# A change to a kernel

A Trainium2 kernel in raw Bass. Each change is traced through the code before it is run; then its result is given, and at the end why.

## The inputs

From the reference program:

~~~python
kernel_name = 'mk_vit_tower_d2_tok_img512_r4_66d335'
~~~

The reference program's inputs, by name, type and shape:

~~~text
x: float32 [8, 32, 32, 29]
L0_tok_W: float32 [29, 128]
L0_attn_Wq: float32 [128, 128]
L0_attn_bq: float32 [128]
L0_attn_Wk: float32 [128, 128]
L0_attn_bk: float32 [128]
L0_attn_Wv: float32 [128, 128]
L0_attn_bv: float32 [128]
L0_attn_Wo: float32 [128, 128]
L0_attn_bo: float32 [128]
L0_attn_gamma: float32 [128]
L0_attn_beta: float32 [128]
L0_ffn_attn_w: float32 [128, 1]
L0_ffn_attn_b: float32 [1]
L0_ffn_gate_w: float32 [128, 8]
L0_ffn_gate_b: float32 [8]
L0_ffn_w1: float32 [8, 128, 512]
L0_ffn_b1: float32 [8, 512]
L0_ffn_w2: float32 [8, 512, 128]
L0_ffn_b2: float32 [8, 128]
L1_attn_W_qkv: float32 [128, 384]
L1_attn_b_qkv: float32 [384]
L1_attn_W_proj: float32 [128, 128]
L1_attn_b_proj: float32 [128]
L1_ffn_Wr: float32 [128, 8]
L1_ffn_W1: float32 [8, 128, 512]
L1_ffn_b1: float32 [8, 512]
L1_ffn_W2: float32 [8, 512, 128]
L1_ffn_b2: float32 [8, 128]
~~~

## The kernel

This version passes the check below. Parts that the changes do not touch are left out, as marked.

~~~python
from contextlib import ExitStack
import concourse.bass as bass
from concourse import mybir
F32 = mybir.dt.float32
F32R = mybir.dt.float32r
BF16 = mybir.dt.bfloat16
I32 = mybir.dt.int32
U32 = mybir.dt.uint32
ALU = mybir.AluOpType
ACT = mybir.ActivationFunctionType
AX = mybir.AxisListType.X
P = 128
EPS = 1e-5
CH = 512
TPC = CH // P
ROW = P + 2
LIMIT = 60.0
class Tally:
    def __init__(self, start, parity=0):
        self.start, self.count, self.parity = start, 0, parity
    def next(self):
        self.count += 1
        return self.start + self.count
    def buffer(self):
        return (self.parity + self.count + 1) % 2
    def ends(self, count):
        assert self.count == count, (self.count, count)
class Core:
    def __init__(self, nc, ctx, tag):
        self.nc, self.ctx, self.tag = nc, ctx, tag
    def sb(self, name, shape, dt=F32):
        return self.ctx.enter_context(self.nc.sbuf_tensor(f"{self.tag}_{name}", shape, dt))
    def ps(self, name, shape):
        return self.ctx.enter_context(self.nc.psum_tensor(f"{self.tag}_{name}", shape, F32))
    def sem(self, name):
        return self.ctx.enter_context(self.nc.semaphore(f"{self.tag}_{name}"))
def split_f32r(nc, eng, hi, lo, src):
    nc.vector.tensor_copy(hi, src)
    eng.drain()
# ... lines 40 to 44 left out
def normalise(nc, dve, src, dst, stat, mv, veps, rs, var_done, rs_done, n, tiles=TPC):
# ... lines 46 to 51 left out
    nc.vector.tensor_scalar(veps[:, :], mv[:, :, 1], EPS, None, ALU.add).then_inc(var_done, 1)
    dve.wait_ge(rs_done, n)
    for i in range(tiles):
        last = nc.vector.tensor_scalar(dst(i), src(i), mv[:, i, 0:1], rs[:, i:i + 1], ALU.subtract, ALU.mult)
    return last
def moments(nc, dve, src, stat, mv, veps, var_done, tiles=TPC):
    for i in range(tiles):
        nc.vector.bn_stats(stat[:, i, :], src(i))
    dve.drain()
    for i in range(tiles):
        nc.vector.bn_aggr(mv[:, i, :], stat[:, i, :])
    dve.drain()
    nc.vector.tensor_scalar(veps[:, :], mv[:, :, 1], EPS, None, ALU.add).then_inc(var_done, 1)
def standardise(nc, src, dst, mv, rs, tiles=TPC):
# ... lines 66 to 71 stand in the diff
    KT = NH
    F = ins["xT"].shape[0]
    CPB = S // CH
    SCALE = float(DH) ** -0.5
# ... lines 76 to 82 stand in the diff
    UPP = 2 * KT
    BPP = UPP // 2
    assert T == NH == 8 and DH == 16 and CPB == 2
# ... lines 86 to 102 stand in the diff
        ks = [c.sb(f"ks{p}", [P, KT, HP * P], F32R) for p in range(2)]
        v = [c.sb(f"v{p}", [P, T, KT, 32]) for p in range(2)]
        n0 = [c.sb(f"n0{p}", [P, T, D]) for p in range(2)]
        xt = [c.sb(f"xt{p}", [F, S]) for p in range(2)]
# ... lines 107 to 121 left out
        most2, bound2, unsafe = c.sb("most2", [1, 2]), c.sb("bound2", [1, 1]), c.sb("unsafe", [1, 1], I32)
        parts = [c.sb(f"parts{p}", [D, 2, 2, HALF], F32R) for p in range(2)]
        stat_e, mv_e, veps_e, rs_e = c.sb("stat_e", [P, TPC, 6]), c.sb("mv_e", [P, TPC, 2]), c.sb("veps_e", [P, TPC]), c.sb("rs_e", [P, TPC])
        stat_f, mv_f, veps_f, rs_f = c.sb("stat_f", [P, TPC, 6]), c.sb("mv_f", [P, TPC, 2]), c.sb("veps_f", [P, TPC]), c.sb("rs_f", [P, TPC])
# ... lines 126 to 168 stand in the diff
        @block.sync
# ... lines 170 to 191 stand in the diff
            for i, n in enumerate(("Wq", "Wk", "Wv", "Wo")):
                sp.dma_start(w_raw[:, i, :], ins[n]).then_inc(w_in, 16)
            for i, n in enumerate(("bq", "bk")):
                sp.dma_start(bcol[:, i:i + 1], ins[n].rearrange("(d o) -> d o", o=1)).then_inc(w_in, 16)
            sp.dma_start(pieces_f[:, :], ins["pieces"]).then_inc(w_in, 16)
            for i, n in enumerate(("bv", "bo", "gamma", "beta", "attn_w")):
                sp.dma_start(brow[:, i, :], ins[n].rearrange("(o d) -> o d", o=1).broadcast_to([P, D])).then_inc(w_in, 16)
# ... lines 199 to 209 stand in the diff
                pool.wait_ge(var_e, b * CPB + (ch + 1))
                nc.gpsimd.tensor_tensor(rs_e[:, :], veps_e[:, :], half[:, 0:TPC], ALU.pow).then_inc(root_e, 1)
            def root_finish(b, half_, second):
                pool.wait_ge(var_f, b * 4 + (half_ * 2 + second + 1))
                nc.gpsimd.tensor_tensor(rs_f[:, :], veps_f[:, :], half[:, 0:TPC], ALU.pow).then_inc(root_f, 1)
            def embed_step(kind, ch, b):
                if kind == "E":
                    root_embed(b, ch)
                elif kind in ("q", "k"):
                    i = "qk".index(kind)
                    pool.wait_ge((qf_done, kf_done)[i], b * CPB + (ch + 1))
                    nc.gpsimd.tensor_tensor(sq[i][ch][:, :], qf[i][ch][:, :], qf[i][ch][:, :], ALU.mult).then_inc(sq_done, 1)
            def stream(b, half_):
                rows = [brow[:, i:i + 1, :].broadcast_to([P, TPC, D]) for i in (2, 3)]
                r = res[half_][:, :, :]
                tiles = bass.ds(b * T + half_ * TPC, TPC)
                pool.wait_ge(normal_done, b * 2 + (half_ + 1))
                nc.gpsimd.tensor_tensor(r, r, rows[0], ALU.mult)
                pool.drain()
                nc.gpsimd.tensor_tensor(r, r, rows[1], ALU.add)
                pool.drain()
                nc.gpsimd.tensor_tensor(H[:, tiles, :], H[:, tiles, :], r, ALU.add).then_inc(stream_done, 1)
            def finish(part, b, half_):
                if part == "add_bias":
                    root_finish(b, half_, 0)
                elif part == "normal":
                    stream(b, half_)
                elif part == "moments":
                    root_finish(b, half_, 1)
            def batch(b, par, prior, more):
                for m in range(BURSTS):
# ... lines 241 to 253 stand in the diff
                pool.drain()
                pool.sem_inc(cleared, 2)
# ... lines 256 to 266 stand in the diff
                for u in range(UNITS):
                    act.wait_ge(qk_done, b * UNITS + (u + 1))
                    act.wait_ge(pv_done, b * UNITS + (u + 1))
                    nc.scalar.activation(probs[u % NPR][:, :], psS[score_buffer(u)][:, :, :].rearrange("p a n -> p (a n)"),
                                         ACT.Exp).then_inc(exp_done, 1)
            act.sem_inc(kparts_out, 16)
            act.wait_ge(cleared, 2)
            for ch in range(CPB):
                redistribute(act, 0, 0, 1, ch)
            rounds(batch)
        @block.tensor
        def _(pe):
            def embed_step(kind, ch, b, par, ps):
                n = b * CPB + (ch + 1)
                if kind == "E":
# ... lines 282 to 285 left out
                    last.then_inc(emb_ps, 1)
# ... lines 287 to 291 left out
                elif kind in ("q", "k"):
                    pe.wait_ge(nt_done, n)
                    hi, lo, done = (wq_hi, wq_lo, q_ps) if kind == "q" else (wk_hi, wk_lo, k_ps)
                    product(nc, ps, hi[:, :], lo[:, :], nT_hi[ch][:, :], nT_lo[ch][:, :]).then_inc(done, 1)
# ... lines 296 to 305 left out
                    last.then_inc(v_ps, 1)
            def keys(b, par, h, kt, rows):
                hp, p = divmod(h, 2)
                return ks[par][64 * p:64 * p + rows, kt, hp * P:(hp + 1) * P]
# ... lines 310 to 316 stand in the diff
                        hp, p = divmod(h, 2)
                        rows, cols = slice(64 * p, 64 * p + KQ), slice(hp * P, (hp + 1) * P)
                        pe.wait_ge(pre_max, j * T + (b * (T * KT) + h + 1))
                        for a in range(2):
                            last = nc.tensor.matmul(psS[FREE[h % 2]][:, a, :], stage[rows, cols], ks[par][rows, 4 * a:4 * a + 4, cols],
                                                    start=True, stop=True)
                        last.then_inc(pre_qk, 1)
                pe.wait_ge(pre_max, (b + 1) * (T * KT) + 2)
                if read:
                    pe.wait_ge(psA_free, read)
                nc.tensor.transpose(psA[:, 0:P], negmax[:, :, :, :].rearrange("p q j h -> p (q j h)"), ident[:, :]).then_inc(gt_ps, 1)
                pe.wait_ge(gparts_done, b + 1)
            def rescue(b, par, read):
                pe.wait_ge(unsafe_done, b + 1)
                pe.sem_inc(waited, 1)
                with pe.If(pe.value_load(unsafe[0:1, 0:1], min_val=0, max_val=1)):
                    maximum(b, par, read)
# ... lines 334 to 342 stand in the diff
                    last = nc.tensor.matmul(psS[score_buffer(u)][:, p, :], ks[par][64 * p:64 * p + KG, kt, hp * P:(hp + 1) * P],
                                            queries(par, hp, p, a), start=True, stop=True)
                last.then_inc(qk_done, 1)
            def weigh(b, par, u):
                hp, rest = divmod(u, UPP)
                a, kt = divmod(rest, KT)
                if rest == 0:
                    pe.wait_ge(o_evac, b * HP + (hp + 1))
                for g in range(4):
                    p, cc = divmod(g, 2)
                    cols = p * CH + cc * HALF
# ... lines 354 to 371 stand in the diff
            def batch(b, par, prior, more):
                uses = psA_uses(b, prior)
                for m in range(BURSTS):
                    pe.wait_ge(exp_done, b * UNITS + (2 * m + 2))
                    if more and m == RESCUE:
                        rescue(b + 1, 1 - par, uses.next())
                        uses.count -= 1
# ... lines 379 to 394 stand in the diff
                if (kind, ch) == ("T", 0):
                    pe.wait_ge(wsplit, 1)
                if (kind, ch) == ("v", 0):
                    rescue(0, 0, 0)
                embed_step(kind, ch, 0, 0, FIRST_PS[kind, ch])
            pe.wait_ge(cleared, 2)
            for u in range(3):
# ... lines 402 to 411 stand in the diff
            dve.sem_inc(pre_qk, 1)
            dve.sem_inc(pre_max, 2)
            nc.vector.memset(worst[:, :, :], 0.0)
            nc.vector.memset(negmax[:, :, :, :], 0.0)
            def embed_read(kind, ch, b, par, ps, free):
                n = b * CPB + (ch + 1)
                dve.drain()
                if kind == "E":
                    dve.wait_ge(emb_ps, n)
                    read = nc.vector.tensor_tensor(H[:, bass.ds(b * T + ch * TPC, TPC), :], ps.rearrange("p (i d) -> p i d", d=D),
                                                   pe_tab[:, ch * TPC:(ch + 1) * TPC, :], ALU.add)
                elif kind == "T":
# ... lines 424 to 432 left out
                else:
                    dve.wait_ge(v_ps, n)
                    if b < 2 and ch == 0:
                        dve.wait_ge(cleared, (2, 4)[b])
                    read = nc.vector.tensor_tensor(v[par][:, ch * TPC:(ch + 1) * TPC, :, 0:DH], ps.rearrange("p (i j d) -> p i j d", j=KT, d=DH),
                                                   brow[:, 0:1, :].rearrange("p o (j d) -> p o j d", d=DH).broadcast_to([P, TPC, KT, DH]),
                                                   ALU.add)
                if free:
                    read.then_inc(psA_free, 1)
            def embed_rest(kind, ch, b, par):
                n = b * CPB + (ch + 1)
                if kind == "E":
                    dve.drain()
                    moments(nc, dve, lambda i: H[:, bass.ds(b * T + (ch * TPC + i), 1), :], stat_e, mv_e, veps_e, var_e)
                elif kind == "T":
                    dve.drain()
                    nc.vector.tensor_copy(nT_hi[ch][:, :], nT[ch][:, :])
                    dve.drain()
# ... lines 451 to 457 stand in the diff
                    nc.vector.tensor_copy(hi, src).then_inc((qf_done, kf_done)[i], 1)
                    dve.drain()
                    nc.vector.tensor_tensor(lo, src, hi.bitcast(F32), ALU.subtract).then_inc((qparts_done, kparts_done)[i], 1)
                elif kind == "N" and ch == CPB - 1:
# ... lines 462 to 476 left out
            def finish(part, b, half_):
                rows = [brow[:, i:i + 1, :].broadcast_to([P, TPC, D]) for i in range(5)]
                r = res[half_]
                tiles = bass.ds(b * T + half_ * TPC, TPC)
                dve.drain()
                if part == "add_bias":
                    nc.vector.tensor_tensor(r[:, :, :], r[:, :, :], rows[1], ALU.add)
                    dve.drain()
                    moments(nc, dve, lambda i: r[:, i, :], stat_f, mv_f, veps_f, var_f)
                elif part == "normal":
                    dve.wait_ge(root_f, b * 4 + (half_ * 2 + 1))
                    standardise(nc, lambda i: r[:, i, :], lambda i: r[:, i, :], mv_f, rs_f).then_inc(normal_done, 1)
                elif part == "moments":
                    dve.wait_ge(stream_done, b * 2 + (half_ + 1))
                    moments(nc, dve, lambda i: H[:, bass.ds(b * T + (half_ * TPC + i), 1), :], stat_f, mv_f, veps_f, var_f)
                    nc.vector.tensor_copy(mean1[:, tiles], mv_f[:, :, 0])
                elif part == "second":
                    dve.wait_ge(root_f, b * 4 + (half_ * 2 + 2))
                    standardise(nc, lambda i: H[:, bass.ds(b * T + (half_ * TPC + i), 1), :], lambda i: r[:, i:i + 1, :], mv_f, rs_f)
                    nc.vector.tensor_copy(rstd1[:, tiles], rs_f[:, :])
                elif part == "score":
                    nc.vector.tensor_tensor(r[:, :, :], r[:, :, :], rows[4], ALU.mult)
# ... lines 499 to 505 stand in the diff
                    for p in range(2):
                        rows = slice(64 * p, 64 * p + KQ)
                        nc.vector.tensor_copy(stage[rows, :].unsqueeze(1), qs[b % 2][rows, bass.ds(j, 1), :]).then_inc(staged, 1)
                    for h in range(T):
                        dve.wait_ge(pre_qk, j * T + (b * (T * KT) + h + 2))
                        dve.sem_inc(waited, 1)
                        nc.vector.tensor_reduce(negmax[:, h % 2, bass.ds(j, 1), h // 2], psS[FREE[h % 2]][:, :, :].rearrange("p a n -> p (a n)"),
                                                AX, ALU.max, negate=True).then_inc(pre_max, 1)
                dve.wait_ge(gt_ps, b + 1)
                nc.vector.tensor_copy(gf[:, :], psA[0:64, 0:P])
                dve.drain()
                nc.vector.tensor_copy(gparts[:, 0, :], gf[:, :])
                dve.drain()
                nc.vector.tensor_tensor(gparts[:, 1, :], gf[:, :], gparts[:, 0, :].bitcast(F32), ALU.subtract)
            def no_maximum():
                dve.sem_inc(pre_max, T * KT)
                dve.sem_inc(gt_ps, 1)
                dve.sem_inc(pre_qk, T * KT)
                dve.sem_inc(staged, 2 * KT)
                nc.vector.memset(gparts[:, :, :].bitcast(F32), 0.0)
# ... lines 526 to 532 stand in the diff
                    maximum(b)
                with dve.Else():
                    no_maximum()
                dve.drain()
# ... lines 537 to 557 stand in the diff
                nc.vector.tensor_tensor(res[t // TPC][:, t % TPC:t % TPC + 2, :], psA[:, 0:2 * P].rearrange("p (q d) -> p q d", q=2),
                                        n0[par][:, t:t + 2, :], ALU.add).then_inc(psA_free, 1)
            def batch(b, par, prior, more):
                for m in range(BURSTS):
                    q, r = divmod(m, BPP)
                    if r == BPP - 1:
# ... lines 564 to 585 stand in the diff
            embed_read("E", 0, 0, 0, FIRST_PS["E", 0], False)
            embed_rest("E", 0, 0, 0)
            embed_read("E", 1, 0, 0, FIRST_PS["E", 1], False)
# ... lines 589 to 596 left out
            dve.sem_inc(wsplit, 1)
# ... lines 598 to 602 left out
                embed_rest(kind, ch, 0, 0)
            dve.drain()
            dve.sem_inc(psA_free, 1)
# ... lines 606 to 615 stand in the diff
    nc.vector.tensor_tensor(more, theirs, mine, ALU.is_gt)
    nc.vector.tensor_tensor(same, theirs, mine, ALU.is_equal)
    dve.drain()
    nc.vector.tensor_tensor(same, same, lower.unsqueeze(1).broadcast_to(shape), ALU.mult)
    dve.drain()
    nc.vector.tensor_tensor(more, more, same, ALU.add)
    dve.drain()
    return nc.vector.tensor_reduce(out, more, AX, ALU.add)
# ... lines 624 to 645 left out
def expert_items(nc, c, block, items, ident, rows, raw1, raw2, rawb1, rawb2, out_func, rows_wait, rows_next, weigh,
# ... lines 647 to 660 left out
    hi_done, x_done, h_ps, g_done, lo_done, y_ps, y_done, t_read = (c.sem(n) for n in "hi_done x_done h_ps g_done lo_done y_ps y_done t_read".split())
# ... lines 662 to 697 left out
    def _(pe):
# ... lines 699 to 714 left out
        def second(it, k, n):
# ... lines 716 to 740 left out
        pe.sem_inc(y_ps, 2)
        pe.sem_inc(t_ps, 2)
# ... lines 743 to 750 left out
    def _(dve):
        def split_x(it, k):
            j, b = items.x_of(it, k), xb(it, k)
            dve.wait_ge(hi_done, j + 1)
            nc.vector.tensor_tensor(x_lo[b][:, :], psX[:, :], x_hi[b][:, :].bitcast(F32), ALU.subtract).then_inc(x_done, 1)
# ... lines 756 to 766 left out
        def low(it, k, n):
            m, i = it * R + k, k % 2
            dve.wait_ge(g_done, m * NB + (n + 1 + NB))
            nc.vector.tensor_tensor(g_lo[i][:, n, :], g[:, n, :], g_hi[i][:, n, :].bitcast(F32), ALU.subtract).then_inc(lo_done, 1)
        def body(it, k, does):
# ... lines 772 to 774 left out
            for n in range(NB):
                if does(1):
                    low(*items.at(it, k, 1), n)
                due, step, ahead = others[n]
                if due:
                    step(*items.at(it, k, ahead))
        dve.sem_inc(g_done, NB)
        dve.sem_inc(lo_done, NB)
        dve.sem_inc(y_done, 2)
        dve.sem_inc(t_read, 1)
# ... lines 785 to 797 left out
def sequence_gates(nc, H, mean1, rstd1, score1, gate, chosen, ins, B, S, D):
    E = ins["w1"].shape[0]
    T = S // P
    NT = B * T
    K = 2
    assert E == B == 8
    with ExitStack() as ctx:
# ... lines 805 to 809 left out
        spread = c.sb("spread", [P, NT, B])
# ... lines 811 to 823 left out
        tab_in, mx_done, pool_done, exp_done, gate_out, gate_in, pe_gate, dve_gate = (c.sem(n) for n in (
# ... lines 825 to 827 left out
        def _(sp):
            for dst, n in ((own[:, :, :], "own"), (lower[:, :, :], "lower"), (places[:, :, :, :], "places")):
                sp.dma_start(dst, ins[n]).then_inc(tab_in, 16)
            sp.dma_start(attn_b[:, :], ins["attn_b"].rearrange("(o d) -> o d", o=1).broadcast_to([P, 1])).then_inc(tab_in, 16)
            sp.dma_start(gate_w[:, :], ins["gate_w"]).then_inc(tab_in, 16)
            sp.dma_start(gate_b[:, :], ins["gate_b"].rearrange("(o d) -> o d", o=1).broadcast_to([B, E])).then_inc(tab_in, 16)
            sp.dma_start(ident_b[:, :], ins["ident"][0:B, 0:B]).then_inc(tab_in, 16)
# ... lines 835 to 838 left out
            sp.dma_start(gate[:, :, :], d_gate.rearrange("(o b) k -> o b k", o=1).broadcast_to([P, B, K])).then_inc(gate_in, 16)
# ... lines 840 to 846 left out
        def _(act):
            act.wait_ge(dve_gate, 1)
            nc.scalar.activation(e_sc[:, :, :], sc[:, :, :], ACT.Exp).then_inc(exp_done, 1)
            act.wait_ge(dve_gate, 6)
            nc.scalar.activation(pr[:, 0, :], lg[:, :], ACT.Exp, bias=nmx[:, :]).then_inc(exp_done, 1)
# ... lines 852 to 864 left out
        def _(dve):
# ... lines 866 to 871 left out
            nc.vector.tensor_tensor(sc[:, :, :], sc[:, :, :], mx_all[:, :].unsqueeze(2).broadcast_to([P, B, T]), ALU.subtract).then_inc(dve_gate, 1)
            dve.wait_ge(exp_done, 1)
            nc.vector.tensor_reduce(zs[:, :], e_sc[:, :, :], AX, ALU.add).then_inc(dve_gate, 1)
# ... lines 875 to 884 left out
            nc.vector.tensor_tensor(spread[:, :, :], own[:, :, :], e_sc[:, :, :].rearrange("p b t -> p (b t)").unsqueeze(2).broadcast_to([P, NT, B]),
                                    ALU.mult).then_inc(dve_gate, 1)
# ... lines 887 to 894 left out
            dve.wait_ge(exp_done, 2)
# ... lines 896 to 919 left out
            nc.vector.tensor_scalar(g2[:, :], g2[:, :], rsm[:, :], None, ALU.mult).then_inc(dve_gate, 1)
def sequence_experts(nc, H, ident, mean1, rstd1, gate, chosen, ins, B, S, D):
    E, _, HID = ins["w1"].shape
    NB = HID // P
    T = S // P
    CPB = S // CH
    K = 2
    assert NB == 4 and CPB == 2
    with ExitStack() as ctx:
# ... lines 929 to 934 left out
        step, f_done, x_ps, t_ps, w1_done, w2_done = (c.sem(n) for n in "step f_done x_ps t_ps w1_done w2_done".split())
        raw1_in, raw2_in = ([c.sem(f"{n}{r}") for r in range(K)] for n in ("raw1_in", "raw2_in"))
# ... lines 937 to 939 left out
        def _(sp):
# ... lines 941 to 951 left out
            with sp.Fori(0, B - 1) as b:
                for r in range(K):
                    for which, done in ((1, w1_done), (2, w2_done)):
                        sp.wait_ge(done, b * K + (r + 1))
                        sp.sem_inc(step, 1)
# ... lines 957 to 976 left out
        expert_items(nc, c, block, items, ident, lambda it, k: f, raw1, raw2, rawb1, rawb2, ACT.Gelu, rows_wait, rows_next, weigh,
                     raw1_in, raw2_in, w1_done, w2_done, x_ps, t_ps, NB, D)
def send_rows(pool, queue, rows, idx, k, T, sent):
    for t in range(T):
        pool.indirect_dma_start(queue, bass.IndirectOffsetOnAxis(ap=idx[:, k, t:t + 1], axis=0), rows[:, k, t, :], None).then_inc(sent, 16)
def block_attention(nc, H, queue, counts, row, idx, sent, ident, half, ins, B, S, D):
    SB = 32
    SG = P // SB
    T = S // P
    G = SB // SG
    E = ins["Wr"].shape[1]
    CPB = S // CH
    K = 2
# ... lines 990 to 993 left out
    with ExitStack() as ctx:
# ... lines 995 to 1003 left out
        before, all_ones = c.sb("before", [P, P]), c.sb("all_ones", [P, P])
# ... lines 1005 to 1013 left out
        same, left, pos, both = (c.sb(n, [P, T, E]) for n in ("same", "left", "pos", "both"))
# ... lines 1015 to 1020 left out
        psO = [c.ps(f"psO{i}", [P, CH]) for i in range(2)]
        psS, psR = c.ps("psS", [P, CH]), c.ps("psR", [P, CH])
        SC, TE = G * SB, T * E
        (w_in, cleared, ready, var_x, root_x, var_z, root_z, f_done, x_ps, hi_done, x_done, xt_done, qk_ps, qk_done, v_ps, v_done, s_ps,
         sub_done, exp_done, diag_done, o_ps, o_done, p_ps, h_done, zn_done, z_ps, z_done, l_ps, gap_done, ex_done, row_done, sel_done,
         pos_ps, slot_done) = (c.sem(n) for n in (
# ... lines 1027 to 1032 left out
        def _(sp):
            for dst, n in ((w_qk[:, :, :], "Wqk"), (w_v[:, :], "Wv1"), (w_proj[:, :], "Wproj"), (w_r[:, :], "Wr"),
                           (bcol[:, :], "b_qkv"), (rev[:, :, :], "rev"), (before[:, :], "before"), (base[:, :, :], "base"),
                           (place_of[:, :, :], "place_of")):
                sp.dma_start(dst, ins[n]).then_inc(w_in, 16)
            sp.dma_start(brow[:, :].rearrange("o (i d) -> o i d", d=D),
                         ins["b_proj"].rearrange("(o i d) -> o i d", o=1, i=1).broadcast_to([1, TPC, D])).then_inc(w_in, 16)
        @block.gpsimd
        def _(pool):
# ... lines 1042 to 1044 left out
            def send(n, lo, hi):
                pool.wait_ge(slot_done, n + 1)
                pool.wait_ge(row_done, n + 1)
                for i in range(lo, hi):
                    k, t = divmod(i, T)
                    pool.indirect_dma_start(queue, bass.IndirectOffsetOnAxis(ap=idx[n % NROW][:, k, t:t + 1], axis=0),
                                            row[n % NROW][:, k, t, :], None).then_inc(sent[n % NROW], 16)
# ... lines 1052 to 1070 left out
        def _(act):
# ... lines 1072 to 1091 left out
            def values(n):
                for h in range(2):
                    act.wait_ge(v_ps, n * 2 + (h + 1))
                    nc.scalar.activation(v[:, h * TPC:(h + 1) * TPC, :], psX[h][:, :].rearrange("p (i d) -> p i d", d=D), ACT.Copy).then_inc(v_done, 1)
# ... lines 1096 to 1142 left out
        def _(pe):
            def turn(n):
                pe.wait_ge(f_done, n + 1)
                for ch in range(CPB):
                    if n:
                        pe.wait_ge(v_done, (n - 1) * 2 + (ch + 1))
                    for i in range(TPC):
                        last = nc.tensor.transpose(psX[ch][:, i * P:(i + 1) * P], f[n % 2][:, ch * TPC + i, :], ident[:, :])
                    last.then_inc(x_ps, 1)
# ... lines 1152 to 1157 left out
            def project(n, ch):
                pe.wait_ge(x_done, n * CPB + (ch + 1))
                cols = slice(ch * CH, (ch + 1) * CH)
                for i in range(2):
                    if ch:
                        pe.wait_ge(qk_done, n * 4 + (i + 1))
                    product(nc, psQ[i][:, :], w_hi[:, i, :], w_lo[:, i, :], x_hi[:, cols], x_lo[:, cols]).then_inc(qk_ps, 1)
            def place(src, s):
                return src[:, s * SB:(s + 1) * SB]
            def values(n):
                pe.wait_ge(xt_done, n * CPB + CPB)
                for g in range(G):
                    last = nc.tensor.matmul(psX[g // TPC][:, g % TPC * D:(g % TPC + 1) * D], xT[:, g * P:(g + 1) * P], w_v[:, :], start=True, stop=True)
                    if g % TPC == TPC - 1:
                        last.then_inc(v_ps, 1)
# ... lines 1173 to 1243 left out
        def _(dve):
            def tile(n, i):
                return H[:, bass.ds(n * T + i, 1), :]
            def moments_of(n, norm, var):
                stat, mv, veps, _ = norm
# ... lines 1249 to 1268 left out
            def weights(b):
# ... lines 1270 to 1278 left out
                for a in range(SG):
                    rows = slice(a * SB, (a + 1) * SB)
                    last = nc.vector.transpose(diag[rows, :, rows], pr[rows, :, :])
                last.then_inc(diag_done, 1)
            def add(b):
# ... lines 1284 to 1361 left out
def plan_tiles(nc, queue, counts, row, idx, sent, tile_e, tile_row, ins, E, B, S, D):
    STRIDE = B * S + CH
    N = tile_e.shape[1]
    M = B * S // CH
    with ExitStack() as ctx:
# ... lines 1367 to 1370 left out
        tiles, ends = c.sb("tiles", [1, 1, E]), c.sb("ends", [1, 1, E])
        over, part = c.sb("over", [1, N, E]), c.sb("part", [1, N, E])
# ... lines 1373 to 1438 left out
def token_experts(nc, queue, result, tile_e, tile_row, ident, ins, B, S, D):
    E, _, HID = ins["W1"].shape
    NB = HID // P
    N = tile_e.shape[1]
    assert NB == 4 and N % 4 == 0
    with ExitStack() as ctx:
# ... lines 1445 to 1449 left out
        rows = [c.sb(f"rows{i}", [P, TPC, ROW]) for i in range(2)]
# ... lines 1451 to 1453 left out
        step, x_ps, t_ps, w1_done, w2_done, meta_done, out_ready, waited = (c.sem(n) for n in "step x_ps t_ps w1_done w2_done meta_done out_ready waited".split())
# ... lines 1455 to 1517 left out
def add_results(nc, H, result, out, B, S, D):
    T = S // P
    with ExitStack() as ctx:
# ... lines 1521 to 1523 left out
        both, summed, stored = c.sem("both"), c.sem("summed"), c.sem("stored")
        with nc.Block() as block:
            def load(eng, k):
                for b in range(B):
                    rows = result[k * B * S + b * S:k * B * S + (b + 1) * S, :]
# ... lines 1529 to 1550 left out
def tower(nc, ins, out):
    B, S, D, NH = 8, 1024, 128, 8
    nc.disable_value_cache = True
    with ExitStack() as ctx:
        c = Core(nc, ctx, "all")
        H = c.sb("H", [P, B * S // P, D])
        ident = c.sb("ident", [P, P])
# ... lines 1558 to 1572 left out
        E = ins["Wr"].shape[1]
        K = 2
        counts = c.sb("counts", [P, E])
        tiles = -(-(K * B * S // CH + E - 1) // 4) * 4
        tile_e, tile_row = c.sb("tile_e", [1, tiles], I32), c.sb("tile_row", [1, tiles], I32)
        queue = nc.dram_tensor("queue", [E * (B * S + CH) + CH, ROW], F32).ap()
        result = nc.dram_tensor("result", [K * B * S, D], F32).ap()
        row = [c.sb(f"row{p}", [P, K, S // P, ROW]) for p in range(3)]
# ... lines 1581 to 1586 left out
def host(inputs):
# ... lines 1588 to 1591 left out
    S, D = h * w, g["L0_tok_W"].shape[1]
# ... lines 1593 to 1602 left out
    E, B = 8, b
# ... lines 1604 to 1615 left out
    CH, K = 512, 2
    M, N = b * S // CH, -(-(K * b * S // CH + 7) // 4) * 4
# ... lines 1618 to 1624 left out
    T = S // 128
# ... lines 1626 to 1631 left out
def kernel(**inputs):
# ... lines 1633 to 1636 left out
    shape = inputs["x"].shape
    S, D = shape[1] * shape[2], inputs["L0_tok_W"].shape[1]
# ... lines 1639 to 1644 left out
~~~

## The check

Each version is built for the chip and then run in the instruction-level simulator with its race detector on. The run must end, and the outputs must be finite and agree with the reference within bounds. A version can fail by a data race, a semaphore race, a deadlock, NaN or inf, wrong values, a read of memory that it has not written, or a refusal by the build. The simulator fills memory that was never written with NaN and refuses most reads of bytes that still belong to an earlier tile.

## Change 1, to the kernel above

~~~diff
--- before.py
+++ after.py
@@ -66,6 +66,18 @@
     for i in range(tiles):
         last = nc.vector.tensor_scalar(dst(i), src(i), mv[:, i, 0:1], rs[:, i:i + 1], ALU.subtract, ALU.mult)
     return last
+def moments(nc, dve, src, stat, mv, veps, var_done, tiles=TPC):
+    for i in range(tiles):
+        nc.vector.bn_stats(stat[:, i, :], src(i))
+    dve.drain()
+    for i in range(tiles):
+        nc.vector.bn_aggr(mv[:, i, :], stat[:, i, :])
+    dve.drain()
+    nc.vector.tensor_scalar(veps[:, :], mv[:, :, 1], EPS, None, ALU.add).then_inc(var_done, 1)
+def standardise(nc, src, dst, mv, rs, tiles=TPC):
+    for i in range(tiles):
+        last = nc.vector.tensor_scalar(dst(i), src(i), mv[:, i, 0:1], rs[:, i:i + 1], ALU.subtract, ALU.mult)
+    return last
 def embed_and_attend(nc, H, ident, half, mean1, rstd1, score1, ins, B, S, D, NH):
     DH = D // NH
     T = S // P
@@ -76,7 +88,7 @@
     NPR, NSC = 4, 3
     HP = T // 2
     HALF = CH // 2
-    PIECES = ((0, 0, 0), (0, 1, 16), (1, 0, 32))
+    HIGH = (0, 1)
     KQ, KG = 48, 50
     UNITS = HP * 2 * KT
     BURSTS = UNITS // 2
@@ -86,17 +98,17 @@
     def score_buffer(u):
         u %= UNITS
         return u % NSC if u < 60 else (0, 1, 2, 1)[u - 60]
-    STEPS = {0: ("E", 0), 4: ("E", 1), 6: ("T", 0), 8: ("q", 0), 12: ("k", 0), 14: ("T", 1), 16: ("q", 1), 20: ("k", 1),
-             22: ("N", 0), 24: ("N", 1), 28: ("v", 0), 30: ("v", 1)}
+    STEPS = {1: ("E", 0), 3: ("E", 1), 5: ("T", 0), 7: ("q", 0), 9: ("k", 0), 11: ("T", 1), 13: ("q", 1), 15: ("k", 1),
+             17: ("N", 0), 19: ("N", 1), 27: ("v", 0), 29: ("v", 1)}
     FIRST = [("E", 0), ("E", 1), ("T", 0), ("q", 0), ("k", 0), ("T", 1), ("q", 1), ("k", 1), ("N", 0), ("N", 1), ("v", 0), ("v", 1)]
-    TURN, BACK, PROJECT = 1, 2, 3
-    RESCUE = 26
+    LATE = 2
+    RESCUE = 22
     FREE = (score_buffer(2 * RESCUE), score_buffer(2 * RESCUE + 1))
-    UPPER = {3: "add_bias", 7: "normal", 10: "moments", 11: "second", 13: "score"}
-    LOWER = {21: "add_bias", 23: "normal", 26: "moments", 27: "second", 29: "score"}
-    APPLY = {1: 0, 5: 1}
-    PSA_PAIR, PSA_EMBED = 3, len(STEPS)
-    PSA_BATCH = PSA_PAIR * HP + PSA_EMBED
+    UPPER = {2: ("moments", 0), 4: ("second", 0), 6: ("score", 0), 10: ("add_bias", 1), 12: ("normal", 1), 18: ("moments", 1), 23: ("second", 1),
+             25: ("score", 1)}
+    LOWER = {26: ("add_bias", 0), 28: ("normal", 0)}
+    APPLY = {2: 0, 4: 1}
+    PSA_BATCH = HP + len(STEPS)
     with ExitStack() as ctx:
         c = Core(nc, ctx, "a0")
         qs = [c.sb(f"qs{p}", [P, KT, HP * P], F32R) for p in range(2)]
@@ -126,43 +138,58 @@
         negmax = c.sb("negmax", [P, 4, KT, HP])
         gf = c.sb("gf", [64, P])
         gparts = c.sb("gparts", [64, 2, P], F32R)
-        o_sb = c.sb("o_sb", [P, CH])
+        o_t, o_n = c.sb("o_t", [P, CH // 32, 32]), c.sb("o_n", [P, CH])
+        rden, ctxT = c.sb("rden", [P, CH // 32]), c.sb("ctxT", [D, 2, P])
         stage = c.sb("stage", [P, HP * P], F32R)
-        rden = c.sb("rden", [P, 4, 4])
-        ctx_tm, ctxT = c.sb("ctx_tm", [P, 2, KT, DH]), c.sb("ctxT", [D, 2, P])
         res = [c.sb(f"res{p}", [P, TPC, D]) for p in range(2)]
         dq = [nc.dram_tensor(f"qparts{p}", [D, 2, 2, HALF], F32).ap() for p in range(2)]
         dk = [nc.dram_tensor(f"kparts{p}", [D, 2, 2, HALF], F32).ap() for p in range(2)]
+        dctx = nc.dram_tensor("contexts", [D, 2, P], F32).ap()
         psS = [c.ps(f"psS{p}", [P, 2, CH]) for p in range(NSC)]
         psO, psA = c.ps("psO", [P, CH]), c.ps("psA", [P, CH])
         (tok_in, pe_in, w_in, wsplit, x_in0, x_in1, emb_ps, var_e, root_e, var_f, root_f, n0_done, nt_ps, nt_done, q_ps, k_ps, v_ps,
-         psA_free, cleared, normal_done, stream_done, qparts_done, kparts_done, qparts_out, kparts_out, stack_in, pre_qk, pre_max, gt_ps,
-         gparts_done, guard_in, qk_done, exp_done, pv_done, o_evac, ht_ps, ctx_done, ct_ps, ctxT_done, staged,
+         psA_free, cleared, normal_done, stream_done, qparts_done, kparts_done, qparts_out, kparts_out, pre_qk, pre_max, gt_ps,
+         gparts_done, guard_in, qk_done, exp_done, pv_done, o_evac, norm_done, ctx_out, ctx_in, staged,
          op_done, sq_done, n_ps, waited, qf_done, kf_done, unsafe_done) = (c.sem(n) for n in (
             "tok_in pe_in w_in wsplit x_in0 x_in1 emb_ps var_e root_e var_f root_f n0_done nt_ps nt_done q_ps k_ps v_ps "
-            "psA_free cleared normal_done stream_done qparts_done kparts_done qparts_out kparts_out stack_in pre_qk pre_max gt_ps "
-            "gparts_done guard_in qk_done exp_done pv_done o_evac ht_ps ctx_done ct_ps ctxT_done staged "
+            "psA_free cleared normal_done stream_done qparts_done kparts_done qparts_out kparts_out pre_qk pre_max gt_ps "
+            "gparts_done guard_in qk_done exp_done pv_done o_evac norm_done ctx_out ctx_in staged "
             "op_done sq_done n_ps waited qf_done kf_done unsafe_done").split())
         x_in = (x_in0, x_in1)
+        stack_in = [[c.sem(f"stack_in{p}{ch}") for ch in range(CPB)] for p in range(2)]
         N_W = 12
-        STACK = 16 * 2 * 2 * len(PIECES) * CPB
+        STACK = 16 * 2 * 2 * 2
         GUARD = 16 * 4
         def rounds(batch):
             for b in range(B):
                 batch(b, b % 2, b > 0, b + 1 < B)
-        def redistribute(eng, b, par, kind, ch):
+        def store_parts(eng, b, kind, ch):
             done, out, dram = ((qparts_done, qparts_out, dq), (kparts_done, kparts_out, dk))[kind]
             eng.wait_ge(done, b * CPB + ch + 1)
             eng.dma_start(dram[ch], parts[kind][:, :, :, :].bitcast(F32)).then_inc(out, 16)
+        def load_parts(eng, b, par, kind, ch):
+            out, dram = ((qparts_out, dq), (kparts_out, dk))[kind]
             eng.wait_ge(out, (b * CPB + ch) * 16 + 32)
-            src = dram[ch].rearrange("(j d) a p t -> d j a p t", d=DH)
+            both = dram[ch].rearrange("(j d) a p t -> p (d a) j t", d=DH)
+            high = dram[ch].rearrange("(j d) a p t -> p d a j t", d=DH)[:, :, HIGH[kind], :, :]
             for p in range(2):
-                for piece in PIECES:
-                    rows = slice(64 * p + piece[2], 64 * p + piece[2] + DH)
-                    eng.dma_start((qs, ks)[kind][par][rows, :, ch * HALF:(ch + 1) * HALF].bitcast(F32),
-                                  src[:, :, piece[kind], p, :]).then_inc(stack_in, 16)
+                for row, src in ((0, both[p]), (2 * DH, high[p])):
+                    rows = slice(64 * p + row, 64 * p + row + src.shape[0])
+                    eng.dma_start((qs, ks)[kind][par][rows, :, ch * HALF:(ch + 1) * HALF].bitcast(F32), src).then_inc(stack_in[par][ch], 16)
+        def redistribute(eng, b, par, kind, ch):
+            store_parts(eng, b, kind, ch)
+            load_parts(eng, b, par, kind, ch)
+        def send_guard(eng, b, par):
+            eng.wait_ge(gparts_done, b + 1)
+            for p in range(2):
+                for i in range(2):
+                    row = 64 * p + KQ + i
+                    eng.dma_start(qs[par][row:row + 1, :, :].bitcast(F32).rearrange("o j (h t) -> o (j h) t", t=P),
+                                 gparts[32 * p:32 * p + 32, i, :].bitcast(F32)).then_inc(guard_in, 16)
+        def wait_guard(eng, b):
+            eng.wait_ge(guard_in, (b + 1) * GUARD)
         def psA_uses(b, prior):
-            return Tally(b * PSA_BATCH - PSA_PAIR) if prior else Tally(0)
+            return Tally(b * PSA_BATCH - LATE) if prior else Tally(0)
         FIRST_BANKS = [psA[:, :], psO[:, :]] + [psS[i][:, a, :] for i in range(NSC) for a in range(2)] + [psS[0][:, 0, :], psS[0][:, 1, :], psO[:, :], psA[:, :]]
         FIRST_PS = {step: FIRST_BANKS[i] for i, step in enumerate(FIRST)}
         block = ctx.enter_context(nc.Block())
@@ -170,22 +197,29 @@
         def _(sp):
             def load_x(b, par):
                 sp.dma_start(xt[par][:, :], ins["xT"][:, bass.ds(b * S, S)]).then_inc(x_in[par], 16)
-            def send_guard(b, par):
-                sp.wait_ge(gparts_done, b + 1)
+            def spread(pair):
+                sp.wait_ge(norm_done, pair + 1)
                 for p in range(2):
-                    for i in range(2):
-                        row = 64 * p + KQ + i
-                        sp.dma_start(qs[par][row:row + 1, :, :].bitcast(F32).rearrange("o j (h t) -> o (j h) t", t=P),
-                                     gparts[32 * p:32 * p + 32, i, :].bitcast(F32)).then_inc(guard_in, 16)
+                    for cc in range(2):
+                        row = 64 * p + 32 * cc
+                        sp.dma_start(dctx[64 * cc:64 * cc + 64, p, :].rearrange("(i d) t -> d i t", d=DH),
+                                     o_n[row:row + DH, :].rearrange("d (i t) -> d i t", t=P)).then_inc(ctx_out, 16)
+                sp.wait_ge(ctx_out, (pair + 1) * 4 * 16)
+                if pair:
+                    sp.wait_ge(op_done, pair)
+                sp.dma_start(ctxT[:, :, :], dctx).then_inc(ctx_in, 16)
             def batch(b, par, prior, more):
-                if more:
-                    if b + 2 < B:
-                        sp.wait_ge(emb_ps, (b + 1) * CPB)
-                        load_x(b + 2, par)
-                    for ch in range(CPB):
-                        for kind in range(2):
-                            redistribute(sp, b + 1, 1 - par, kind, ch)
-                    send_guard(b + 1, 1 - par)
+                if prior:
+                    spread(b * HP - 1)
+                if b + 2 < B:
+                    sp.wait_ge(emb_ps, (b + 1) * CPB)
+                    load_x(b + 2, par)
+                for q in range(CPB):
+                    if more:
+                        redistribute(sp, b + 1, 1 - par, 0, q)
+                        redistribute(sp, b + 1, 1 - par, 1, q)
+                    spread(b * HP + q)
+                spread(b * HP + 2)
             sp.dma_start(w_tok[:, :], ins["Wtok"]).then_inc(tok_in, 16)
             load_x(0, 0)
             sp.dma_start(pe_tab[:, :, :], ins["pe"].rearrange("(t p) d -> p t d", p=P)).then_inc(pe_in, 16)
@@ -199,11 +233,11 @@
             load_x(1, 1)
             sp.sem_inc(qparts_out, 16)
             sp.wait_ge(cleared, 2)
-            for ch in range(CPB):
-                redistribute(sp, 0, 0, 0, ch)
-            send_guard(0, 0)
+            redistribute(sp, 0, 0, 0, 0)
+            redistribute(sp, 0, 0, 0, 1)
             sp.wait_ge(cleared, 4)
             rounds(batch)
+            spread(B * HP - 1)
         @block.gpsimd
         def _(pool):
             def root_embed(b, ch):
@@ -241,13 +275,15 @@
                     if more and m in STEPS:
                         embed_step(*STEPS[m], b + 1)
                     if prior and m in UPPER:
-                        finish(UPPER[m], b - 1, 1)
+                        part, half_ = UPPER[m]
+                        finish(part, b - 1, half_)
                     if m in LOWER:
-                        finish(LOWER[m], b, 0)
+                        part, half_ = LOWER[m]
+                        finish(part, b, half_)
+                    if more and m == RESCUE - 1:
+                        send_guard(pool, b + 1, 1 - par)
             def clear(par):
-                nc.gpsimd.memset(v[par][:, :, :, :], 0.0)
-                pool.drain()
-                nc.gpsimd.memset(v[par][:, :, :, DH:DH + 1], 1.0)
+                nc.gpsimd.memset(v[par][:, :, :, DH:], 1.0)
                 for q in range(2):
                     pool.drain()
                     nc.gpsimd.memset(ks[par][64 * q + 32:64 * q + 64, :, :].bitcast(F32), 1.0)
@@ -256,11 +292,12 @@
             clear(0)
             for kind, ch in FIRST:
                 embed_step(kind, ch, 0)
+            send_guard(pool, 0, 0)
             pool.drain()
             clear(1)
             rounds(batch)
-            for part in UPPER.values():
-                finish(part, B - 1, 1)
+            for part, half_ in UPPER.values():
+                finish(part, B - 1, half_)
         @block.scalar
         def _(act):
             def batch(b, par, prior, more):
@@ -310,7 +347,8 @@
             def queries(par, hp, p, a):
                 return qs[par][64 * p:64 * p + KG, :, hp * P:(hp + 1) * P].rearrange("k (c a i) t -> k c a i t", c=2, a=2)[:, :, a, :, :]
             def maximum(b, par, read):
-                pe.wait_ge(stack_in, (b + 1) * STACK)
+                for ch in range(CPB):
+                    pe.wait_ge(stack_in[b % 2][ch], (b // 2 + 1) * STACK)
                 with pe.Fori(0, KT) as j:
                     pe.wait_ge(staged, j * 2 + (b * 2 * KT + 2))
                     for h in range(T):
@@ -334,9 +372,10 @@
             def scores(b, par, u):
                 if u >= UNITS:
                     b, par, u = b + 1, 1 - par, u - UNITS
+                if u % (UNITS // CPB) == 0:
+                    pe.wait_ge(stack_in[par][u // (UNITS // CPB)], (b // 2 + 1) * STACK)
                 if u == 0:
-                    pe.wait_ge(stack_in, (b + 1) * STACK)
-                    pe.wait_ge(guard_in, (b + 1) * GUARD)
+                    wait_guard(pe, b)
                 hp, rest = divmod(u, UPP)
                 a, kt = divmod(rest, KT)
                 for p in range(2):
@@ -354,18 +393,8 @@
                     last = nc.tensor.matmul(psO[32 * g:32 * g + 32, a * HALF:(a + 1) * HALF], v[par][:, 2 * hp + p, kt, :],
                                             probs[u % NPR][:, cols:cols + HALF], start=(kt == 0), stop=(kt == KT - 1))
                 last.then_inc(pv_done, 1)
-            def turn(pair):
-                pe.wait_ge(o_evac, pair + 2)
-                for i in range(4):
-                    last = nc.tensor.transpose(psA[:, i * P:(i + 1) * P], o_sb[:, i * P:(i + 1) * P], ident[:, :])
-                last.then_inc(ht_ps, 1)
-            def turn_back(pair):
-                pe.wait_ge(ctx_done, pair + 1)
-                for p in range(2):
-                    last = nc.tensor.transpose(psA[:, p * P:(p + 1) * P], ctx_tm[:, p, :, :].rearrange("p j d -> p (j d)"), ident[:, :])
-                last.then_inc(ct_ps, 1)
             def project(pair):
-                pe.wait_ge(ctxT_done, pair + 1)
+                pe.wait_ge(ctx_in, (pair + 1) * 16)
                 for p in range(2):
                     last = nc.tensor.matmul(psA[:, p * P:(p + 1) * P], ctxT[:, p, :], w_raw[:, 3, :], start=True, stop=True)
                 last.then_inc(op_done, 1)
@@ -379,16 +408,16 @@
                     for u in (2 * m + 3, 2 * m + 4):
                         if u < UNITS or more:
                             scores(b, par, u)
+                    q, r = divmod(m, BPP)
+                    pair = b * HP + (q - LATE)
+                    if r == 0 and pair >= 0:
+                        pe.wait_ge(psA_free, uses.next())
+                        project(pair)
                     for u in (2 * m, 2 * m + 1):
                         weigh(b, par, u)
-                    q, r = divmod(m, BPP)
-                    pair = b * HP + (q - 1)
                     if more and m in STEPS:
                         pe.wait_ge(psA_free, uses.next())
                         embed_step(*STEPS[m], b + 1, 1 - par, psA[:, :])
-                    if r in (TURN, BACK, PROJECT) and (q or prior):
-                        pe.wait_ge(psA_free, uses.next())
-                        {TURN: turn, BACK: turn_back, PROJECT: project}[r](pair)
             pe.sem_inc(pv_done, NPR)
             pe.wait_ge(tok_in, 16)
             for kind, ch in FIRST:
@@ -402,10 +431,10 @@
                 scores(0, 0, u)
             pe.wait_ge(psA_free, 1)
             rounds(batch)
-            uses = Tally((B - 1) * PSA_BATCH - PSA_PAIR + PSA_PAIR * HP)
-            for step in (turn, turn_back, project):
+            uses = Tally((B - 1) * PSA_BATCH - LATE + HP)
+            for pair in range(B * HP - LATE, B * HP):
                 pe.wait_ge(psA_free, uses.next())
-                step(B * HP - 1)
+                project(pair)
         @block.vector
         def _(dve):
             dve.sem_inc(o_evac, 1)
@@ -451,7 +480,7 @@
                     nc.vector.tensor_tensor(nT_lo[ch][:, :], nT[ch][:, :], nT_hi[ch][:, :].bitcast(F32), ALU.subtract).then_inc(nt_done, 1)
                 elif kind in ("q", "k"):
                     i = "qk".index(kind)
-                    hi, lo = (parts[i][:, a, :, :].rearrange("d p (l t) -> d l p t", t=P) for a in range(2))
+                    hi, lo = (parts[i][:, a, :, :].rearrange("d p (l t) -> d l p t", t=P) for a in (HIGH[i], 1 - HIGH[i]))
                     src = qf[i][ch][:, :].rearrange("d (l p t) -> d l p t", p=2, t=P)
                     dve.drain()
                     dve.wait_ge((qparts_out, kparts_out)[i], n * 16)
@@ -499,7 +528,8 @@
                     dve.drain()
                     nc.vector.tensor_reduce(score1[:, tiles], r[:, :, :], AX, ALU.add)
             def maximum(b):
-                dve.wait_ge(stack_in, (b + 1) * STACK)
+                for ch in range(CPB):
+                    dve.wait_ge(stack_in[b % 2][ch], (b // 2 + 1) * STACK)
                 with dve.Fori(0, KT) as j:
                     dve.wait_ge(pre_qk, j * T + (b * (T * KT) + 1))
                     dve.sem_inc(waited, 1)
@@ -526,7 +556,7 @@
             def guard(b):
                 dve.drain()
                 if b:
-                    dve.wait_ge(guard_in, b * GUARD)
+                    wait_guard(dve, b - 1)
                 dve.wait_ge(unsafe_done, b + 1)
                 dve.sem_inc(waited, 1)
                 with dve.If(dve.value_load(unsafe[0:1, 0:1], min_val=0, max_val=1)):
@@ -537,21 +567,16 @@
                 dve.sem_inc(gparts_done, 1)
             def out_of_psum(b, hp):
                 dve.wait_ge(pv_done, b * UNITS + ((hp + 1) * UPP + NPR))
-                nc.vector.tensor_copy(o_sb[:, :], psO[:, :]).then_inc(o_evac, 1)
+                nc.vector.transpose(o_t[:, :, :].rearrange("p k e -> p (k e)"), psO[:, :]).then_inc(o_evac, 1)
             def divide(pair):
-                dve.wait_ge(ht_ps, pair + 1)
-                o = psA[:, :].rearrange("p (i g e) -> p i g e", i=4, e=32)
-                nc.vector.reciprocal(rden[:, :, :].unsqueeze(3), o[:, :, :, DH:DH + 1])
-                dve.drain()
-                nc.vector.tensor_tensor(ctx_tm[:, :, :, :].rearrange("p q (c i) d -> p i (q c) d", c=2), o[:, :, :, 0:DH],
-                                        rden[:, :, :].unsqueeze(3).broadcast_to([P, 4, 4, DH]), ALU.mult).then_inc(psA_free, 1)
-                dve.drain()
-                dve.sem_inc(ctx_done, 1)
-            def evacuate(pair):
-                dve.wait_ge(ct_ps, pair + 1)
-                nc.vector.tensor_copy(ctxT[:, :, :], psA[:, 0:2 * P].rearrange("p (q t) -> p q t", q=2)).then_inc(psA_free, 1)
-                dve.drain()
-                dve.sem_inc(ctxT_done, 1)
+                dve.drain()
+                nc.vector.reciprocal(rden[:, :].unsqueeze(2), o_t[:, :, DH:DH + 1])
+                dve.drain()
+                nc.vector.tensor_tensor(o_t[:, :, 0:DH], o_t[:, :, 0:DH], rden[:, :].unsqueeze(2).broadcast_to([P, CH // 32, DH]), ALU.mult)
+                dve.drain()
+                if pair:
+                    dve.wait_ge(ctx_out, pair * 4 * 16)
+                nc.vector.transpose(o_n[:, :], o_t[:, :, :].rearrange("p k e -> p (k e)")).then_inc(norm_done, 1)
             def add_input(pair, par, hp):
                 dve.wait_ge(op_done, pair + 1)
                 t = 2 * hp
@@ -564,22 +589,20 @@
                         out_of_psum(b, q)
                     if more and m in STEPS:
                         embed_read(*STEPS[m], b + 1, 1 - par, psA[:, :], True)
-                    if q or prior:
-                        pair, hp = b * HP + (q - 1), (q - 1) % HP
-                        if r == TURN:
-                            divide(pair)
-                        elif r == BACK:
-                            evacuate(pair)
-                        elif r == PROJECT:
-                            add_input(pair, par if q else 1 - par, hp)
+                    if r == 0 and (q >= LATE or prior):
+                        add_input(b * HP + (q - LATE), par if q >= LATE else 1 - par, (q - LATE) % HP)
+                    if r == 0 and (q or prior):
+                        divide(b * HP + (q - 1))
                     if more and m in STEPS:
                         embed_rest(*STEPS[m], b + 1, 1 - par)
                     if more and m in APPLY:
                         embed_apply(APPLY[m], b + 1, 1 - par)
                     if prior and m in UPPER:
-                        finish(UPPER[m], b - 1, 1)
+                        part, half_ = UPPER[m]
+                        finish(part, b - 1, half_)
                     if m in LOWER:
-                        finish(LOWER[m], b, 0)
+                        part, half_ = LOWER[m]
+                        finish(part, b, half_)
                     if more and m == RESCUE - 1:
                         guard(b + 1)
             dve.wait_ge(pe_in, 16)
@@ -606,10 +629,11 @@
             rounds(batch)
             out = B * HP - 1
             divide(out)
-            evacuate(out)
-            add_input(out, (B - 1) % 2, HP - 1)
-            for part in UPPER.values():
-                finish(part, B - 1, 1)
+            for part, half_ in UPPER.values():
+                if (part, half_) == ("add_bias", 1):
+                    for pair in range(B * HP - LATE, B * HP):
+                        add_input(pair, (B - 1) % 2, pair % HP)
+                finish(part, B - 1, half_)
 def rank(nc, dve, out, more, same, p, lower):
     shape = list(more.shape)
     mine, theirs = p.unsqueeze(3).broadcast_to(shape), p.unsqueeze(2).broadcast_to(shape)
~~~

### Trace

1. The hunks, in order.
- Hunk 1 places `moments` and `standardise` before `embed_and_attend`.
- Constants: `HIGH` replaces `PIECES`. `STEPS`, `RESCUE` (22), `UPPER`, `LOWER` and `APPLY` are rescheduled. `LATE = 2`, and `PSA_BATCH = HP + len(STEPS)`.
- Buffers and semaphores: `o_t`, `o_n` and DRAM `dctx` arrive; `o_sb` and `ctx_tm` go. `stack_in` becomes one semaphore per parity and `ch`.
- `redistribute` is split, with two DMAs per `p`. `send_guard` moves to Pool.
- SP gains `spread`. `clear` fills `v[..., DH:]` with 1.0.
- PE loses `turn` and `turn_back`; `project` moves to r == 0. `scores` waits per `ch`.
- DVE: `out_of_psum` and `divide` use 32x32 transposes. `add_input` moves to r == 0, two pairs late.

2. Stacked operands. `dram[ch]` is [128, 2, 2, 256] with strides 1024, 512, 256, 1. In `(d a)`, d steps 1024 and a steps 512, so the merge is one dim of 32 rows. `both[p]` is [32, 8, 256] and lands on rows 0:32; `high[p]` is [16, 8, 256] on rows 32:48. For q, slot 0 is hi; for k, slot 1 is hi. Row 2d gives q_hi·k_lo, row 2d+1 gives q_lo·k_hi, and rows 32:48 give hi·hi. Those are the same three products as before. Closed.

3. Counts of `stack_in`. Each (parity, ch) receives 2 kinds x 2 p x 2 DMAs x 16 = 128 per batch, and `STACK = 16 * 2 * 2 * 2` is 128. Batches 0 and 2 share a semaphore, waited as 128 and 256 by `(b // 2 + 1) * STACK`. Closed.

4. The transposed normalisation. `out_of_psum` gives o_t[32g+c, k, e] = psO[32g+e, 32k+c]. Element e = 16 is the denominator, because `v[..., DH:]` is 1.0. `v` is 32 wide, so all 32 rows of each group of psO are written. `divide` drains, inverts, multiplies and transposes back, so o_n[32g+d, col] is normalised. VectorE reads PSUM as its only tensor input and writes SBUF, which the Trainium skill allows. Row 64p + 32cc equals 32g, and column i*128+t belongs to group j = 4cc+i of `(j d)`, so `dctx[64cc + 16i + d, p, t]` matches the layout `ctxT` needs. Closed.

5. Turns of psA. Batch 0 has 12 embed steps plus projects at m = 16 and 24, so 14 uses. Batch 1 starts at 16 - 2 = 14. Every key of `STEPS` is odd, so no project shares its m with a step. The tail starts at 7*16 - 2 + 4 = 114, equal to 14 + 6*16 + 4 uses already made in batches 0 to 7. Closed.

6. Can SP, DVE and PE block one another? Pair 4b is divided at m = 8. Its `spread` follows the ch 0 redistributions (q at 7, k at 9), and PE needs it at m = 16. Pair 4b+1 is divided at m = 16, after ch 1 (13, 15), and is needed at 24. Before overwriting `ctxT`, SP waits `op_done` of the preceding pair, which PE projects at the same m as the division or, for the final pair, in the tail ahead of its own project. Pool waits for `gparts_done` at m = 21, where DVE runs `guard`, and PE's guard wait comes at u = 64, in m = 30. No cycle is found.

7. `o_t` and `o_n`. `divide` of one pair at r == 0 precedes the next `out_of_psum` at r == 7 on DVE. `o_n` is rewritten only after `dve.wait_ge(ctx_out, pair * 4 * 16)`, which counts every earlier store. Closed.

8. Is `dq[1]` read to the end before it is rewritten? The load of batch b, q, ch 1 is known complete on PE only at u = 32, which `scores` reaches at m = 14 (2*14+4). The projection `13: ("q", 1)` is issued at m = 13, with scores only to u = 30. Its result leads through `qparts_done` to SP's next store into `dq[1]`. No printed wait on that path covers the earlier load, except in the untaken-or-taken `maximum`. The k store follows m = 15 and is covered. Both DMAs sit on SP's queue; the Trainium skill says nothing orders DMAs across the 16 engines. This is a possible DRAM race, though in time the load is about a batch old.

9. Is `dctx` safe? `add_input(n)` waits `op_done` n+1, which follows PE's wait on `ctx_in`, and `divide(n+1)` comes after it at the same m. The store of n+1 is thus ordered after the load of n. The tail differs: `divide(out)` for pair 31 runs before `add_input(30)`, so pair 31's stores have no wait on pair 30's load. This is a second possible same-queue race.

10. The halves of `res`. In batch b, `add_input` fills hp 2 and 3 of b-1 at m = 0 and 8, and `("add_bias", 1)` runs at 10. hp 0 and 1 of b arrive at 16 and 24, and `("add_bias", 0)` runs at 26. `res[0]` is last scored at m = 6 and `res[1]` at m = 25, before their next writes at 16 and at 0. Closed.

11. `add_input` also reads `n0[par][:, t:t + 2, :]`. Is that tile still the right batch? `n0` has two buffers. In batch b at m = 8, q = 1 is below LATE, so pair 4b-1 reads `n0[1 - par][:, 6:8, :]`, data of batch b-1. The diff sets `APPLY = {2: 0, 4: 1}`, and DVE calls `embed_apply(APPLY[m], b + 1, 1 - par)` at m = 4 for ch 1, whose tiles are 4 to 7 of the same parity.

12. The body of `embed_apply` is left out. The schedule narrows it: E at 1 and 3 supplies H and the moments, and T at 5 and 11 turns the normalised tiles. `n0_done` is the signal between, and a call with ch, batch and parity placed just after each E is the evident writer of `n0`. In the earlier version `APPLY` was `{1: 0, 5: 1}` and the last `add_input` of b-1 ran at r = PROJECT = 3, hence m = 3, before ch 1 was applied at 5. The new order reverses this: write at 4, read at 8.

13. With numbers: in batch 1, par = 1. At m = 4, `n0[0][:, 4:8]` receives batch 2. At m = 0, hp 2 of batch 0 had already read tiles 4 and 5. At m = 8, hp 3 of batch 0 reads tiles 6 and 7, now holding batch 2. Both accesses are DVE instructions in program order, separated by drains, so no race is reported for them; the bytes are written and finite. The residual of the last two tiles is wrong for batches 0 to 5. Batch 6 escapes, because `more` is false in batch 7, and batch 7 ends in the tail.

14. Weighing. The residual fault occurs on every schedule and adds another image's normalised embedding to a quarter of the tokens of six batches, far beyond rounding. The DRAM orderings of steps 8 and 9 are real gaps, but separated widely in time and on one queue, so a race report is the second candidate. The forecast is wrong values from the overwritten `n0`.

Verdict before the run: it gives wrong values (chance of passing: 6 in 100).

### Result

The version failed with a data race.

~~~text
RaceCondition: Single-core race (core 0)
WRITE(contexts) without proper synchronization with prior op READ(contexts) that updates a0_ctx_in to 496, but this WRITE only waited on a0_ctx_in >= 480. Both are SDMA packets (numbered per (queue, engine) ring, over the whole run, in the order their producers registered them): prior is packets on HWDGE queue of SP (qSPDynamicHW) engines 0,1,2,3,4,5,6,7,8,9,10,11,12,13,14,15 (#327 on engine 0); current is packets on HWDGE queue of SP (qSPDynamicHW) engines 0,1,2,3,4,5,6,7,8,9,10,11,12,13,14,15 (#328 on engine 0): the two DMAs spray these bytes over their engines differently (or the simulator  [cut]
Prior Instruction I-560 :  SP DMACopy wait:S[a0_op_done]>=30 out=[dt.float32@a0_ctxT_set:[[256, 128], [1, 256]]] in=[dt.float32@contexts_set:[[256, 128], [1, 256]]] queue=qSPDynamicHW mode=Copy oob_is_err=True cce_op=AluOpType.bypass single_packet=False ant_dge_precooked=True  update:S[a0_ctx_in]+=16
Current Instruction I-562 :  SP DMACopy wait:S[a0_norm_done]>=32 out=[dt.float32@contexts_set:[[256, 16], [4096, 4], [1, 128]]] in=[dt.float32@a0_o_n_set:[[512, 16], [128, 4], [1, 128]]] queue=qSPDynamicHW mode=Copy oob_is_err=True cce_op=AluOpType.bypass single_packet=False ant_dge_precooked=True  update:S[a0_ctx_out]+=16
~~~

## Trying a fix

Step 9 found this: I-560 is pair 30's `ctxT` load, which brings `a0_ctx_in` to 496; I-562 is a pair 31 store into `dctx`, known only after 480. `spread` must wait for the preceding load. Step 13's late reader of `n0` also needs its overwrite moved.

~~~diff
--- before.py
+++ after.py
@@ -108,5 +108,5 @@
              25: ("score", 1)}
     LOWER = {26: ("add_bias", 0), 28: ("normal", 0)}
-    APPLY = {2: 0, 4: 1}
+    APPLY = {2: 0, 8: 1}
     PSA_BATCH = HP + len(STEPS)
     with ExitStack() as ctx:
@@ -200,4 +200,6 @@
             def spread(pair):
                 sp.wait_ge(norm_done, pair + 1)
+                if pair:
+                    sp.wait_ge(ctx_in, pair * 16)
                 for p in range(2):
                     for cc in range(2):
~~~

For pair 31 the new wait is 31 * 16 = 496, so every read of `dctx` ends before the store; that load is already issued, so no cycle arises. At m = 8 DVE runs `add_input` before `embed_apply`, which keeps tiles 6 and 7 until read, and T of ch 1 comes at 11. The main risk is the left-out wait of T at 5: were it to count both chunks, the move would deadlock. It likely counts one. Chance of passing: 84 in 100.

The patched version passed the check.

The run confirms both hunks together; neither was tested alone, and the patched version was not run on a chip. The new wait cures the race. Inside batches DVE's order already implied it, so the wait adds an order only in the tail. Moving `divide(out)` behind `add_input` of pair 30 is another place. The `APPLY` hunk rests on the left-out body of `embed_apply`; the feared deadlock at T did not occur.

## Why change 1 failed

The Trainium skill's DMA page decides it: DMAs on one queue are not ordered across the 16 engines. On one engine's ring a later write comes after an earlier read, but the message says that this load and this store spread the bytes over the engines differently. As long as both use the same `dctx`, the store therefore needs a wait that shows the load complete: one that covers the load's full completion count, directly or through another engine, or the full count of a later DMA on the same queue that uses all 16 engines. By that rule a chip could read pair 31's bytes as pair 30's; this was not run on one. Before the change no DRAM buffer stood here: contexts went through `psA` to `ctxT`, handed over by `ct_ps` and `psA_free`.

The trace in hindsight. Step 9 named the exact pair; step 14 misranked it. It called the orderings "separated widely in time and on one queue", but that did not order this pair: in the tail only the `norm_done` wait stands between the load and the store on SP, and it does not show the load complete. The race detector also acts during the run, before outputs are compared, so a certain race precedes wrong values.

Step 8's finding, that no wait covers the earlier load, is false. Before SP reaches that store, `spread(b * HP)` waits `ctx_out` for stores queued after the batch's stack loads. Those stores use all 16 engines, and an increment lands after every earlier write of its engine, so the loads have finished. That the checker credits this is likely, not shown; the patched version passed with no wait added there.

Steps 11 to 13 stand on the printed order, though the body of `embed_apply` is left out and the wrong values were never seen in a run. The patched version applies ch 1 at m = 8, where `add_input` runs first.

To carry over. When a DRAM staging buffer is reused for every item, recheck the store-after-load order in the peeled tail, where the consumer call that carried it may come later than in the loop. Rank a conflicting pair that nothing orders above a wrong-value fault under a running race detector.
